# A change to a kernel

A Trainium2 kernel in Tile for eight cores. Each change is traced through the code before it is run; then its result is given, and at the end why.

## The inputs

From the reference program:

~~~python
kernel_name = 'mk_adaln_d1_jaxref_r4_a8c630'
_drawn_inputs = setup_float32
def setup_float32(seed: int=0):
    np.random.seed(seed)
    _w = jnp.asarray
    def _L0_attn_setup():
        import jax, jax.numpy as jnp
        import numpy as np
        B, S, DIM = (2, 512, 256)
        H, DH = (16, 64)
        WIN = 128
        key = jax.random.key(0)
        k1, k2, k3 = jax.random.split(key, 3)
        x = jax.random.normal(k1, (B, S, DIM), dtype=jnp.float32)
        Wqkv = jax.random.normal(k2, (DIM, 3 * H * DH), dtype=jnp.float32) * DIM ** (-0.5)
        Wout = jax.random.normal(k3, (H * DH, DIM), dtype=jnp.float32) * (H * DH) ** (-0.5)
        return {'x': x, 'Wqkv': Wqkv, 'Wout': Wout}
    _L0_attn_in = _L0_attn_setup()
    def _L0_ffn_setup():
        import math
        import jax, jax.numpy as jnp
        import numpy as np
        B, L, D, FF, E, K = (4, 512, 256, 1024, 8, 2)
        CAPACITY_FACTOR = 1.25
        T = B * L
        CAP = math.ceil(CAPACITY_FACTOR * T * K / E)
        key = jax.random.key(0)
        ks = jax.random.split(key, 7)
        return {'h': jax.random.normal(ks[0], (B, L, D), dtype=jnp.float32), 'gate_w': 0.02 * jax.random.normal(ks[1], (E, D), dtype=jnp.float32), 'gate_b': jnp.zeros((E,), dtype=jnp.float32), 'W1': 0.02 * jax.random.normal(ks[2], (E, D, FF), dtype=jnp.float32), 'b1': jnp.zeros((E, FF), dtype=jnp.float32), 'W2': 0.02 * jax.random.normal(ks[3], (E, FF, D), dtype=jnp.float32), 'b2': jnp.zeros((E, D), dtype=jnp.float32)}
    _L0_ffn_in = _L0_ffn_setup()
    _L0_c = _w((lambda *s: np.random.randn(*s).astype(np.float32) * 0.05)(2, 256))
    _L0_wmod = _w((lambda *s: np.random.randn(*s).astype(np.float32) * 0.05)(256, 6 * 256) * 256 ** (-0.5))
    _d = {'L0_attn_x': _L0_attn_in['x'], 'L0_attn_Wqkv': _L0_attn_in['Wqkv'], 'L0_attn_Wout': _L0_attn_in['Wout'], 'L0_ffn_gate_w': _L0_ffn_in['gate_w'], 'L0_ffn_gate_b': _L0_ffn_in['gate_b'], 'L0_ffn_W1': _L0_ffn_in['W1'], 'L0_ffn_b1': _L0_ffn_in['b1'], 'L0_ffn_W2': _L0_ffn_in['W2'], 'L0_ffn_b2': _L0_ffn_in['b2'], 'L0_c': _L0_c, 'L0_wmod': _L0_wmod}
    _x0 = _d['L0_attn_x']
    _d['L0_attn_x'] = jax.random.normal(jax.random.fold_in(jax.random.key(0), 1), (2, 2048, 256), dtype=_x0.dtype)
    del _x0
    return _d
def setup_float32(seed=0):
    import zlib
    import numpy as np
    out = dict(_drawn_inputs(seed))
    spreads = {'L0_ffn_gate_b': (0.0, 0.8), 'L0_ffn_b1': (0.0, 0.8), 'L0_ffn_b2': (0.0, 0.8)}
    factors = {'L0_ffn_gate_w': 5.811, 'L0_ffn_W1': 7.522, 'L0_ffn_W2': 6.024}
    for name, (base, spread) in spreads.items():
        noise = np.random.default_rng([zlib.crc32(name.encode()), seed]).standard_normal(out[name].shape)
        drawn = base * np.exp(spread * noise) if base else spread * noise
        out[name] = jnp.asarray(drawn.astype(out[name].dtype))
    for name, factor in factors.items():
        out[name] = (out[name] * factor).astype(out[name].dtype)
    return out
def setup_inputs():
    return {k: jnp.asarray(v).astype(jnp.bfloat16) for k, v in setup_float32(0).items()}
~~~

## The kernel

This version passes the check below. Parts that the changes do not touch are left out, as marked.

~~~python
import concourse.bass as bass
import concourse.tile as tile
from concourse import mybir
BF = mybir.dt.bfloat16
HF = mybir.dt.float16
F32 = mybir.dt.float32
U32 = mybir.dt.uint32
I32 = mybir.dt.int32
ACTF = mybir.ActivationFunctionType
ALU = mybir.AluOpType
AX = mybir.AxisListType
ENG = mybir.EngineType
# ... lines 13 to 19 left out
def kernel(tc, ins, outs):
# ... lines 21 to 24 left out
    W1, b1, W2, b2 = ins["L0_ffn_W1"], ins["L0_ffn_b1"], ins["L0_ffn_W2"], ins["L0_ffn_b2"]
# ... lines 26 to 29 left out
    with tc.sbuf_pool(name="const", bufs=1) as cp, tc.sbuf_pool(name="work", bufs=2) as wp, \
            tc.psum_pool(name="ps", bufs=1) as pp:
        bufs = {"s": 3, "a": 4, "acc": 1}
        def psum(tag, shape, dt, name):
            return pp.tile(shape, dt, name=name, tag=tag, bufs=bufs[tag])
        nc.scalar.preload_act_table_set("natural_log_exp_and_others")
        x_sb = cp.tile([128, 5, 256], BF, name="x_sb")
# ... lines 37 to 41 left out
        cT = cp.tile([128, 2], BF, name="cT")
        nc.scalar.dma_start(out=cT[:], in_=c[0, :].rearrange("(k p) -> p k", p=128))
        wmod_sb = cp.tile([128, 2, 1536], BF, name="wmod_sb")
        wmod_r = wmod[:, :].rearrange("(k p) e -> p k e", p=128)
        nc.scalar.dma_start(out=wmod_sb[:, :, 0:512], in_=wmod_r[:, :, 0:512])
        wqkv_sb = cp.tile([128, 2, 3072], BF, name="wqkv_sb")
# ... lines 48 to 51 left out
        wout_sb = cp.tile([128, 8, 256], BF, name="wout_sb")
        nc.sync.dma_start(out=wout_sb[:], in_=Wout[:, :].rearrange("(k p) e -> p k e", p=128))
        gw8 = cp.tile([8, 256], BF, name="gw8")
        nc.sync.dma_start(out=gw8[:], in_=gate_w[:, :])
        gbias = cp.tile([128, 8], BF, name="gbias")
# ... lines 57 to 65 stand in the diff
            nc.sync.dma_start(out=w1_sb[:, e], in_=W1[e].rearrange("(k p) f -> p k f", p=128))
            nc.sync.dma_start(out=w2_sb[:, e], in_=W2[e].rearrange("(k p) d -> p k d", p=128))
        order = tc.manual_schedule(engines={ENG.PE, ENG.DVE, ENG.Activation, ENG.Pool})
        order.__enter__()
        wz = cp.tile([128, 512], BF, name="wz")
# ... lines 71 to 80 left out
        nc.gpsimd.affine_select(out=ident[:], in_=ones_f[:], compare_op=ALU.is_equal, fill=0.0, base=0,
                                pattern=[[-1, 128]], channel_multiplier=1)
        ones_b = cp.tile([128, 128], BF, name="ones_b")
        nc.vector.memset(ones_b[:], 1.0)
        tri_b = cp.tile([128, 128], BF, name="tri_b")
        nc.gpsimd.affine_select(out=tri_b[:], in_=ones_b[:], compare_op=ALU.is_ge, fill=0.0, base=0,
# ... lines 87 to 107 left out
        nc.vector.tensor_scalar(out=fmask[:], in0=flag[:], scalar1=-1.0, scalar2=1e30, op0=ALU.add, op1=ALU.mult)
# ... lines 109 to 116 left out
        ident_b = cp.tile([128, 128], BF, name="ident_b")
        nc.vector.tensor_copy(ident_b[:], ident[:])
        ce = cp.tile([128, 2], F32, name="ce")
        nc.scalar.activation(out=ce[:], in_=cT[:], func=ACTF.Exp, scale=-1.0)
        nc.vector.tensor_scalar(out=ce[:], in0=ce[:], scalar1=1.0, scalar2=None, op0=ALU.add)
        nc.vector.reciprocal(out=ce[:], in_=ce[:])
        sc = cp.tile([128, 2], F32, name="sc")
        nc.vector.tensor_tensor(out=sc[:], in0=cT[:], in1=ce[:], op=ALU.mult)
# ... lines 125 to 139 left out
        side = ["a"]
# ... lines 141 to 144 left out
        def gate(g, m):
            shape = list(m.shape)
            sg = wp.tile(shape, F32, name="sg%d" % shape[1], bufs=1)
            nc.vector.tensor_scalar(out=sg[:], in0=m, scalar1=0.0, scalar2=2.0, op0=ALU.is_ge, op1=ALU.mult)
            yield
            mag = wp.tile(shape, F32, name="mag%d" % shape[1], bufs=1)
            nc.vector.scalar_tensor_tensor(out=mag[:], in0=sg[:], scalar=-1.0, in1=m, op0=ALU.add, op1=ALU.mult)
            yield
            nc.vector.tensor_scalar(out=mag[:], in0=mag[:], scalar1=0.25, scalar2=None, op0=ALU.max)
            yield
            nc.vector.scalar_tensor_tensor(out=g, in0=sg[:], scalar=-1.0, in1=mag[:], op0=ALU.add, op1=ALU.mult)
            yield
# ... lines 157 to 165 left out
        def ln1(blocks, between=lambda: None):
# ... lines 167 to 183 left out
            nc.scalar.activation(out=h_n[:, last, :], in_=x_sb[:, last, :], func=ACTF.Identity, scale=rs1[:, last - lo:last - lo + 1],
                                 bias=nmr[:, 0:1])
# ... lines 186 to 205 left out
        def emit(g, n=1000):
            for _ in range(n):
                if next(g, "end") == "end":
                    return
# ... lines 210 to 218 left out
        def v_half(j, hf):
            yield "psum"
            ps = psum(side[0], [128, 512], F32, "vps")
            for k in range(2):
                nc.tensor.matmul(ps[:], lhsT=hT[:, k, j * 128:(j + 1) * 128],
                                 rhs=wqkv_sb[:, k, 2048 + hf * 512:2048 + (hf + 1) * 512], start=(k == 0), stop=(k == 1))
            yield
            dst = v_sb[:, j, hf * 8:hf * 8 + 8, 0:64]
            src = ps[:].rearrange("p (h d) -> p h d", d=64)
            if j == 0 and hf == 0:
                nc.vector.tensor_scalar(out=dst, in0=src, scalar1=flag[:, 0:1], scalar2=None, op0=ALU.mult)
            elif j == 0:
                nc.scalar.activation(out=dst, in_=src, func=ACTF.Identity, scale=flag[:, 0:1])
            elif hf == 0:
                nc.vector.tensor_copy(dst, src)
            else:
                nc.scalar.copy(out=dst, in_=src)
            yield
        def qk_pair(hf, p):
            q0 = 256 * hf
            ps = psum("a", [128, 512], F32, "qps")
# ... lines 240 to 244 left out
            ps = psum("a", [128, 512], F32, "kps")
# ... lines 246 to 292 left out
        def sums_in_range(hf):
# ... lines 294 to 300 left out
            ps = psum("a", [1, 32], F32, "okp")
            nc.tensor.matmul(ps[:], lhsT=one_c[:], rhs=eq[:], start=True, stop=True)
            yield
            ok = wp.tile([1, 1], I32, name="ok")
            nc.vector.tensor_reduce(out=ok[:], in_=ps[:], op=ALU.min, axis=AX.X)
# ... lines 306 to 308 left out
        def attend_safe(hf, acc):
            bank, bank2 = [psum("s", [128, 512], F32, "bank%d" % i) for i in range(2)]
            ss = wp.tile([128, 512], F32, name="ss", tag="ohw", bufs=1)
            ptt = wp.tile([128, 512], HF, name="ptt", tag="ohw2", bufs=1)
            o = wp.tile([128, 2, 128], F32, name="so", tag="yb", bufs=1)
            col = wp.tile([128, 4], F32, name="col", bufs=1)
            mx, rc = col[:, 0:2], col[:, 2:4]
            nc.tensor.matmul(acc[:].rearrange("p a b -> p (a b)"), lhsT=wz[:, 0:128], rhs=wz[:], start=True, stop=True)
            qp = wp.tile([128, 256], HF, name="qp", bufs=1)
            kp = wp.tile([128, 384], HF, name="kp", bufs=1)
            vp = wp.tile([128, 3, 130], HF, name="vp", bufs=1)
            wo = wp.tile([128, 256], HF, name="wo", bufs=1)
            with tc.For_i(0, 8) as p:
# ... lines 322 to 325 left out
                for i in range(2):
# ... lines 327 to 334 left out
                    if kb == 0:
                        nc.vector.tensor_scalar(out=s3[:, :, 0:128], in0=s3[:, :, 0:128], scalar1=fmask[:, 0:1], scalar2=None, op0=ALU.add)
                    for base, sgn in ((-1, 1), (128, -1)):
                        nc.gpsimd.affine_select(out=s3, in_=s3, compare_op=ALU.is_ge, fill=-1e30, base=base,
                                                pattern=[[0, 2], [sgn, 256]], channel_multiplier=-sgn)
                    nc.vector.tensor_reduce(out=mx, in_=s3, op=ALU.max, axis=AX.X)
                    nc.vector.tensor_scalar(out=mx, in0=mx, scalar1=-0.125, scalar2=None, op0=ALU.mult)
                    for h in range(2):
                        nc.scalar.activation(out=s3[:, h, :], in_=s3[:, h, :], func=ACTF.Exp, scale=0.125, bias=mx[:, h:h + 1])
# ... lines 344 to 351 left out
                    nc.vector.reciprocal(out=rc.unsqueeze(2), in_=av[:, :, 64:65])
                    nc.vector.tensor_tensor(out=o[:, i, :].rearrange("p (h d) -> p h d", h=2), in0=av[:, :, 0:64],
                                            in1=rc.unsqueeze(2).to_broadcast([128, 2, 64]), op=ALU.mult)
# ... lines 355 to 358 left out
                    nc.tensor.matmul(acc[:, i, :], lhsT=ptt[:, i * 128:(i + 1) * 128], rhs=wo[:],
                                     start=False, stop=True, skip_group_check=True)
        gwm = cp.tile([128, 2, 8], F32, name="gwm")
        cstB = cp.tile([128, 8], F32, name="cstB")
# ... lines 363 to 368 stand in the diff
        ga_b = cp.tile([128, 256], F32, name="ga_b")
        def prep_ga():
            yield "psum"
            yield from mod_cols(4, 12)
            nc.vector.tensor_scalar(out=cb1[:], in0=modT[:, 4, :], scalar1=1.0, scalar2=None, op0=ALU.add)
            yield "psum"
            gp = psum(side[0], [128, 512], F32, "gp")
            mod_rows(gp, 0, 2)
            mod_rows(gp, 1, 4)
            yield
            nc.vector.tensor_scalar(out=cbR[:], in0=gp[:, 256:512], scalar1=1.0, scalar2=None, op0=ALU.add)
            yield
            yield from gate(ga_b[:], gp[:, 0:256])
        def prep_sb():
            yield "psum"
            gp = psum(side[0], [128, 512], F32, "gp")
            mod_rows(gp, 0, 3)
            yield
            nc.vector.tensor_copy(sbR[:], gp[:, 0:256])
# ... lines 388 to 397 stand in the diff
            nc.vector.tensor_copy(sbB[:], sb.unsqueeze(2).to_broadcast([128, 2, 128]))
            yield "psum"
            ps = psum(side[0], [128, 256], BF, "gwp")
            for k in range(2):
                nc.tensor.transpose(ps[:, k * 8:(k + 1) * 8], gw8[:, k * 128:(k + 1) * 128], ident_b[0:8, 0:8])
            nc.tensor.transpose(ps[:, 128:256], b1n[:], ident_b[:])
            yield
            nc.vector.tensor_copy(gwTf[:].rearrange("p a b -> p (a b)"), ps[:, 0:16])
            yield
            nc.vector.tensor_copy(b1f[:].rearrange("p a b -> p (a b)"), ps[:, 128:192])
            yield
            for k in range(2):
                nc.vector.tensor_scalar(out=gwm[:, k, :], in0=gwTf[:, k, :], scalar1=cb1[:, k:k + 1], scalar2=None, op0=ALU.mult)
            yield "psum"
            ps2 = psum(side[0], [128, 512], F32, "cstp")
            for k in range(2):
                nc.tensor.matmul(ps2[:, 0:8], lhsT=sbB[:, k, :], rhs=gwTf[:, k, :], start=(k == 0), stop=(k == 1))
            for k in range(2):
                nc.tensor.matmul(ps2[:, 8:16], lhsT=ones_f[:], rhs=gwm[:, k, :], start=(k == 0), stop=(k == 1))
            yield
            nc.vector.tensor_tensor(out=cstB[:], in0=ps2[:, 0:8], in1=gbias[:], op=ALU.add)
            nc.vector.tensor_copy(sumB[:], ps2[:, 8:16])
            yield
        x1 = cp.tile([128, 4, 256], F32, name="x1")
        mv2 = cp.tile([128, 4, 2], F32, name="mv2")
        rs2 = cp.tile([128, 4], F32, name="rs2")
        mb2 = cp.tile([128, 4], F32, name="mb2")
        h2b = cp.tile([128, 4, 256], BF, name="h2b")
        lg = cp.tile([128, 4, 8], F32, name="lg")
        def post(hf, acc):
            bl = slice(2 * hf, 2 * hf + 2)
            for i in range(2):
                nc.vector.tensor_tensor(out=x1[:, 2 * hf + i, :], in0=acc[:, i, :], in1=x_sb[:, 1 + 2 * hf + i, :], op=ALU.add)
                yield
            st = wp.tile([128, 2, 6], F32, name="st")
            for i in range(2):
                nc.vector.bn_stats(out=st[:, i, :], in_=x1[:, 2 * hf + i, :])
# ... lines 435 to 439 left out
            for i in range(2):
                for k in range(2):
                    nc.tensor.transpose(tq[:, (2 * i + k) * 128:(2 * i + k + 1) * 128], x1[:, 2 * hf + i, k * 128:(k + 1) * 128], ident[:])
            yield
            nc.scalar.activation(out=rs2[:, bl], in_=mv2[:, bl, 1], func=ACTF.Ln, bias=eps_t[:, 0:1])
            x1T = wp.tile([128, 512], F32, name="x1T", bufs=1)
            nc.scalar.copy(out=x1T[:], in_=tq[:])
            yield
            nc.scalar.activation(out=rs2[:, bl], in_=rs2[:, bl], func=ACTF.Exp, scale=-0.5)
# ... lines 449 to 455 left out
            nc.vector.scalar_tensor_tensor(out=mb2[:, bl], in0=mv2[:, bl, 0], scalar=-1.0, in1=rs2[:, bl], op0=ALU.mult, op1=ALU.mult)
            cs = wp.tile([128, 2, 8], F32, name="cs")
            for i in range(2):
                nc.vector.scalar_tensor_tensor(out=cs[:, i, :], in0=sumB[:], scalar=mb2[:, 2 * hf + i:2 * hf + i + 1], in1=cstB[:], op0=ALU.mult, op1=ALU.add)
            yield
            for i in range(2):
# ... lines 462 to 476 stand in the diff
            yield
        m8 = cp.tile([128, 4, 8], F32, name="m8")
        ix = cp.tile([128, 4, 8], U32, name="ix")
        oh = cp.tile([128, 4, 3, 8], BF, name="oh")
        slot = cp.tile([128, 4, 2], F32, name="slot")
        prb = cp.tile([128, 4, 2], F32, name="prb")
# ... lines 483 to 488 left out
        done = set()
        def routing(hf):
# ... lines 491 to 497 left out
            nc.vector.tensor_tensor(out=oh[:, bl, 0:2, :], in0=ix[:, bl, 0:2].unsqueeze(3).to_broadcast([128, 2, 2, 8]),
                                    in1=iota8[:].unsqueeze(1).unsqueeze(1).to_broadcast([128, 2, 2, 8]), op=ALU.is_equal)
            yield
            nc.vector.tensor_tensor(out=oh[:, bl, 2, :], in0=oh[:, bl, 0, :], in1=oh[:, bl, 1, :], op=ALU.add)
            yield "psum"
            ps = psum("a", [128, 512], F32, "cps")
            f = lambda i: oh[:, 2 * hf + i].rearrange("p c e -> p (c e)")
            nc.tensor.matmul(ps[:, 48:72], lhsT=ones_b[:], rhs=f(0), start=True, stop=False)
            nc.tensor.matmul(ps[:, 48:72], lhsT=ones_b[:], rhs=f(1), start=False, stop=True)
            nc.tensor.matmul(ps[:, 0:24], lhsT=tri_b[:], rhs=f(0), start=True, stop=True)
            nc.tensor.matmul(ps[:, 24:48], lhsT=ones_b[:], rhs=f(0), start=True, stop=False)
            nc.tensor.matmul(ps[:, 24:48], lhsT=tri_b[:], rhs=f(1), start=False, stop=True)
            yield
            cc = cc_[hf]
            nc.vector.tensor_copy(cc[:].rearrange("p i f -> p (i f)"), ps[:, 0:72])
            yield
            n_e = cc[:, 2, 16:24]
            inc = incs[hf] = wp.tile([128, 8], F32, name="inc")
            if hf == 0:
                nc.vector.tensor_scalar(out=nb[0][:, 0, :], in0=n_e, scalar1=1.0, scalar2=None, op0=ALU.max)
# ... lines 518 to 523 stand in the diff
            else:
                nr = wp.tile([128, 8], F32, name="nr", bufs=1)
                m = 8 - E0
                nc.vector.tensor_copy(nr[:, 0:m], n_e[:, E0:8])
                nc.vector.tensor_copy(nr[:, m:8], n_e[:, 0:E0])
                nc.vector.scalar_tensor_tensor(out=nb[1][:, 0, :], in0=n_e, scalar=1.0, in1=n0m[:], op0=ALU.max, op1=ALU.add)
                yield
                nc.vector.tensor_tensor_scan(out=inc[:], data0=nr[:], data1=zero8[:], initial=0.0, op0=ALU.add, op1=ALU.add)
                nc.vector.tensor_tensor(out=nb[1][:, 1, E0:8], in0=inc[:, 0:m], in1=nr[:, 0:m], op=ALU.subtract)
                nc.vector.tensor_tensor(out=nb[1][:, 1, 0:E0], in0=inc[:, m:8], in1=nr[:, m:8], op=ALU.subtract)
                done.add(1)
            yield
        def places(hf):
            bl = slice(2 * hf, 2 * hf + 2)
            cc, inc = cc_[hf], incs[hf]
            nc.vector.tensor_copy(inc[:], nb[hf][:, 1, :])
            yield
            sl = wp.tile([128, 2, 8], F32, name="sl")
            nc.vector.tensor_tensor(out=sl[:], in0=cc[:, 0:2, 16:24], in1=inc[:].unsqueeze(1).to_broadcast([128, 2, 8]), op=ALU.add)
            yield
            sl2 = wp.tile([128, 2, 2, 8], F32, name="sl2")
            nc.vector.tensor_tensor(out=sl2[:], in0=sl[:].unsqueeze(2).to_broadcast([128, 2, 2, 8]), in1=oh[:, bl, 0:2, :], op=ALU.mult)
            yield
            nc.vector.tensor_reduce(out=slot[:, bl, :], in_=sl2[:], op=ALU.add, axis=AX.X)
            yield
        def probs():
            ex = wp.tile([128, 4, 8], F32, name="ex", bufs=1)
            nc.vector.tensor_tensor(out=ex[:], in0=m8[:], in1=m8[:, :, 0:1].to_broadcast([128, 4, 8]), op=ALU.subtract)
            yield
            nc.scalar.activation(out=ex[:], in_=ex[:], func=ACTF.Exp)
            yield
            yield
            se = wp.tile([128, 4, 1], F32, name="se", bufs=1)
            nc.vector.tensor_reduce(out=se[:], in_=ex[:], op=ALU.add, axis=AX.X)
            yield
            nc.vector.reciprocal(out=se[:], in_=se[:])
            yield
            nc.vector.tensor_tensor(out=prb[:], in0=ex[:, :, 0:2], in1=se[:].to_broadcast([128, 4, 2]), op=ALU.mult)
            yield
        ybT = [cp.tile([128, 2, 768], BF, name="ybT%d" % h) for h in range(2)]
# ... lines 564 to 576 left out
        chain = []
        waiting = []
        def fill(psum_ok=True):
            if waiting and not psum_ok:
                return
            waiting.clear()
            while chain:
                try:
                    if next(chain[0]):
                        waiting.append(1)
                    return
                except StopIteration:
                    chain.pop(0)
        late = {}
        jobs = [(0, e) for e in range(E0)] + [(2, e) for e in range(E0, 8)] + [(1, e) for e in range(E0)]
        G = len(jobs)
        class Experts:
# ... lines 594 to 597 left out
            def load(self, hf):
                self.posr[hf] = wp.tile([128, 2, 8], F32, name="posr%d" % hf, bufs=1)
                oh2 = oh[:, 2 * hf:2 * hf + 2, 2, :]
                if hf == 0:
                    nc.vector.tensor_tensor(out=self.posr[0][:], in0=cc_[0][:, 0:2, 16:24], in1=oh2, op=ALU.mult)
                else:
                    p1 = wp.tile([128, 2, 8], F32, name="posq", bufs=1)
                    nc.vector.tensor_tensor(out=p1[:], in0=cc_[1][:, 0:2, 16:24], in1=n0m[:].unsqueeze(1).to_broadcast([128, 2, 8]), op=ALU.add)
                    nc.vector.tensor_tensor(out=self.posr[1][:], in0=p1[:], in1=oh2, op=ALU.mult)
                ld = lambda ap, et, lo, hi: nc.values_load_multi_w_load_instructions(
                    ap, engines=[et], min_val=lo, max_val=hi, skip_runtime_bounds_check_because=why)[1]
                es = slice(0, E0 if hf == 0 else 8)
                self.ns[hf] = {key: ld(nb[hf][0:1, 0, es], engs[key][1], 1, 512) for key in ("dve", "pe", "act")}
                self.base[hf] = ld(nb[hf][0:1, 1, :], ENG.Activation, 0, 512)
                if hf == 1:
                    self.n0 = ld(n0i[0:1, E0:8], ENG.Activation, 0, 256)
            def pick(self, g):
# ... lines 615 to 617 left out
                for key in ("dve", "pe", "act"):
                    eng = engs[key][0]
                    one, step = consts[key]
# ... lines 621 to 633 left out
                for b in ((0, 1), (2, 3), (0, 1, 2, 3))[hf]:
                    wide = 512 if both else 256
                    if both:
                        tag = "h_n" if b < 2 else "hT"
                        if tag not in late:
                            late[tag] = cp.tile([128, 2, 512], BF, name="ohm" + tag, tag=tag)
# ... lines 640 to 645 left out
            def gather(self, g):
                hf, e = jobs[g]
                spe = self.shp["pe", g]
                ohe = self.ohe.pop(g)
                both = hf == 2
                if both:
                    if "xgm" not in late:
                        late["xgm"] = cp.tile([128, 2, 2, 512], BF, name="xgm", tag="wout_sb")
                    xg = late["xgm"][:, g % 2]
                    pss = [psum(tag, [128, 512], F32, "xps")[:] for tag in ("a", "acc")]
                else:
                    xg = wp.tile([128, 2, 256], BF, name="xg", bufs=3)
                    ps = psum("a", [128, 2, 256], F32, "xps")
                    pss = [ps[:, 0, :], ps[:, 1, :]]
                for k in range(2):
                    for i, (b, o) in enumerate(ohe):
                        nc.tensor.matmul(pss[k].shape_from_register(spe), lhsT=h2b[:, b, k * 128:(k + 1) * 128],
                                         rhs=o.shape_from_register(spe), start=(i == 0), stop=(i == len(ohe) - 1))
                if both:
                    sd, sa_ = self.shp["dve", g], self.shp["act", g]
                    nc.vector.tensor_copy(xg[:, 0, :].shape_from_register(sd), pss[0].shape_from_register(sd))
                    nc.scalar.activation(out=xg[:, 1, :].shape_from_register(sa_), in_=pss[1].shape_from_register(sa_), func=ACTF.Identity)
                else:
                    s2 = self.shp["dve2", g]
                    nc.vector.tensor_copy(xg[:].shape_from_register(s2), ps[:].shape_from_register(s2))
                self.xg[g] = xg
            def rest(self, g, i):
                for _ in range(self.rates[jobs[g][0]][i]):
                    fill()
            def mm1(self, g, f0):
                hf, e = jobs[g]
                spe, sact = self.shp["pe", g], self.shp["act", g]
                xg = self.xg[g]
                hm = self.hm.setdefault(g, [])
                if hf == 2:
                    sd = self.shp["dve", g]
                    for f in range(f0, f0 + 4):
                        on_act = f % 2 == 0
                        o = psum("s" if on_act else "a", [128, 512], F32, "hps")
                        for k in range(2):
                            nc.tensor.matmul(o[:].shape_from_register(spe), lhsT=w1_sb[:, e, k, f * 128:(f + 1) * 128],
                                             rhs=xg[:, k, :].shape_from_register(spe), start=(k == 0), stop=(k == 1))
                        if on_act:
                            m = wp.tile([128, 512], BF, name="hw%d" % f, tag="hm%d" % f, bufs=2)
                        else:
                            if "hv" not in late:
                                late["hv"] = cp.tile([128, 2, 4, 512], BF, name="hv", tag="v_sb")
                            m = late["hv"][:, g % 2, f // 2, :]
                        if on_act:
                            nc.scalar.activation(out=m[:].shape_from_register(sact), in_=o[:].shape_from_register(sact),
                                                 func=ACTF.Relu, bias=b1f[:, e, f:f + 1])
                        else:
                            nc.vector.tensor_scalar(out=m.shape_from_register(sd), in0=o[:].shape_from_register(sd),
                                                    scalar1=b1f[:, e, f:f + 1], scalar2=0.0, op0=ALU.add, op1=ALU.max)
                            self.rest(g, f // 2 % 2)
                        hm.append(m[:] if on_act else m)
                    return
                sdve2 = self.shp["dve2", g]
                for f in (f0, f0 + 2):
                    on_act = f == f0
                    o = psum("s" if on_act else "a", [128, 2, 256], F32, "hps")
                    for j in range(2):
                        for k in range(2):
                            nc.tensor.matmul(o[:, j, :].shape_from_register(spe), lhsT=w1_sb[:, e, k, (f + j) * 128:(f + j + 1) * 128],
                                             rhs=xg[:, k, :].shape_from_register(spe), start=(k == 0), stop=(k == 1 and on_act))
                        if not on_act:
                            c0 = e * 8 + f + j
                            nc.tensor.matmul(o[:, j, :].shape_from_register(spe), lhsT=b1n[:],
                                             rhs=ident_b[:, c0:c0 + 1].to_broadcast([128, 256]).shape_from_register(self.shp["pe0", g]),
                                             start=False, stop=True)
                    m = wp.tile([128, 2, 256], BF, name="hm%d" % f, bufs=2)
                    if on_act:
                        for j in range(2):
                            nc.scalar.activation(out=m[:, j, :].shape_from_register(sact), in_=o[:, j, :].shape_from_register(sact),
                                                 func=ACTF.Relu, bias=b1f[:, e, f + j:f + j + 1])
                    else:
                        nc.vector.tensor_scalar(out=m[:].shape_from_register(sdve2), in0=o[:].shape_from_register(sdve2),
                                                scalar1=0.0, scalar2=None, op0=ALU.max)
                    self.rest(g, 0 if on_act else 1)
                    hm += [m[:, 0, :], m[:, 1, :]]
            def y(self, g, k):
                if jobs[g][0] == 2:
                    return ytiles[k][:].rearrange("p a b -> p (a b)")
                return ytiles[g % 2][:, k, :]
            def mm2(self, g, k):
                e = jobs[g][1]
# ... lines 732 to 741 stand in the diff
                    y = self.y(g, k)
                    nc.scalar.copy(out=ybT[0][:, k, bass.ds(self.base[0][e], 256)], in_=y[:, 0:256])
# ... lines 744 to 764 stand in the diff
        every = cp.tile([128, 8, 16], F32, name="every")
        cw = cp.tile([128, 4, 2], F32, name="cw")
        def exchange_counts():
            cnt2 = cp.tile([128, 16], F32, name="cnt2")
            nc.vector.tensor_tensor(out=cnt2[:], in0=cc_[0][:, 2, 0:16], in1=cc_[1][:, 2, 0:16], op=ALU.add)
            with tc.collective(replica_groups=[list(range(8))], shared_outs=[every[:]], sems=1) as cc:
                (recv,) = cc.sems
                inc = cc.remote_dma_broadcast_einops(every[:], cnt2[:], remote_sem=recv, repeat="R p f -> S p R f")
                cc.wait_inc(recv, inc, acquire=[every[:]])
            yield
        def keep_weights():
            base = cp.tile([128, 16], F32, name="base")
            ev2 = cp.tile([128, 16, 8], F32, name="ev2")
            nc.vector.tensor_tensor(out=ev2[:], in0=every[:].rearrange("p r f -> p f r"),
                                    in1=ltm[:].unsqueeze(1).to_broadcast([128, 16, 8]), op=ALU.mult)
            yield
            nc.vector.tensor_reduce(out=base[:], in_=ev2[:], op=ALU.add, axis=AX.X)
            yield
            base1 = cp.tile([128, 16], F32, name="base1")
            nc.vector.tensor_tensor(out=base1[:], in0=base[:], in1=cc_[0][:, 2, 0:16], op=ALU.add)
            pos = cp.tile([128, 4, 16], F32, name="pos")
            for hf, b in ((0, base), (1, base1)):
                nc.vector.tensor_tensor(out=pos[:, 2 * hf:2 * hf + 2, :], in0=cc_[hf][:, 0:2, 0:16],
                                        in1=b[:].unsqueeze(1).to_broadcast([128, 2, 16]), op=ALU.add)
                yield
# ... lines 790 to 798 stand in the diff
            if hf == 0:
                late["ohs"] = cp.tile([128, 2, 2, 2, 512], BF, name="ohs", tag="kT")
            ohs_ = late["ohs"]
            for i in range(2):
                for ch in range(2):
                    nc.gpsimd.tensor_scalar(out=ohs_[:, hf, i, ch, :], in0=iotaS[:], scalar1=slot[:, 2 * hf + i, ch:ch + 1], scalar2=None,
                                            op0=ALU.is_equal)
                    yield
        def diagonals(hf):
            if hf == 0:
                late["diag"] = wp.tile([128, 4, 2, 128], BF, name="diag", tag="ohw", bufs=1)
            diag = late["diag"]
            for i in range(2):
                for ch in range(2):
                    b = 2 * hf + i
                    nc.vector.tensor_scalar(out=diag[:, b, ch, :], in0=ident_b[:], scalar1=cw[:, b, ch:ch + 1], scalar2=None, op0=ALU.mult)
                yield
        def weights(hf):
            ohs_, diag = late["ohs"], late["diag"]
            for j in range(2):
# ... lines 819 to 826 left out
                nc.scalar.copy(out=ohT[hf][:, 2 * j:2 * j + 2, :], in_=wps[:])
                yield
        res = [cp.tile([128, 2, 256], BF, name="res%d" % h) for h in range(2)]
        combined = set()
        def combine(hf):
            yb = wp.tile([128, 4, 256], BF, name="yb", bufs=1)
            for j in range(2):
                yt = psum("a", [128, 2, 256], BF, "ytp")
                for s in range(2):
                    for k in range(2):
                        q = 2 * j + s
                        nc.tensor.transpose(yt[:, s, k * 128:(k + 1) * 128], ybT[hf][:, k, q * 128:(q + 1) * 128], ident_b[:])
                yield
                nc.vector.tensor_tensor(out=yb[:, 2 * j:2 * j + 2, :], in0=yt[:], in1=gb_b[:].unsqueeze(1).to_broadcast([128, 2, 256]), op=ALU.mult)
                yield
# ... lines 842 to 849 stand in the diff
                if i == 1:
                    combined.add(hf)
                yield
        of = out[:, :, :].rearrange("b s d -> (b s) d").rearrange("(r i p) d -> p r i d", r=8, p=128)
        def send(hf, work=()):
            fin = cp.tile([128, 2, 8, 256], BF, name="fin%d" % hf, tag="wqkv_sb" if hf == 0 else "kq")
            with tc.collective(replica_groups=[list(range(8))], shared_outs=[fin[:, 0], fin[:, 1]], sems=2) as cc:
                for w in work:
                    emit(w)
# ... lines 859 to 863 left out
                nc.sync.dma_start(out=of[:, :, 2 * hf + i, :], in_=fin[:, i])
        for j in (1, 2, 0):
            for h in range(2):
                emit(v_half(j, h))
# ... lines 868 to 874 stand in the diff
                    fill(psum_ok or t >= 9 or side[0] == "acc")
            def project(u):
                hf, p = seq[u]
                if p == 0:
                    accs[hf] = psum("acc", [128, 2, 256], F32, "acc")
                attn_proj(p, oTs.pop(u), accs[hf])
            if t + 1 < N:
                qk_pair(*seq[t + 1])
                if t == 11:
                    while chain:
                        fill()
                    project(7)
# ... lines 887 to 892 stand in the diff
                rest()
            if t < N:
                pts[t] = attn_scores(*seq[t])
                rest()
            mid()
            if t - 3 in os_:
                oTs[t - 3] = attn_tr(*seq[t - 3], os_.pop(t - 3))
            if t - 4 in oTs:
                project(t - 4)
            rest(True)
# ... lines 903 to 909 stand in the diff
            at(t, 1 if t < 6 else 2)
            if 2 <= t:
                nc.gpsimd.tensor_tensor(out=woutg[:, t - 2, :], in0=wout_sb[:, t - 2, :], in1=ga_b[:], op=ALU.mult)
        nc.gpsimd.tensor_tensor(out=woutg[:, 7, :], in0=wout_sb[:, 7, :], in1=ga_b[:], op=ALU.mult)
        while chain:
            fill()
        chain.append(sums_in_range(0))
# ... lines 917 to 928 stand in the diff
        y_psum("a")
        at(16, 0)
        ex.pick(2)
        ex.gather(1)
        ex.mm1(0, 0)
        at(17, 0)
# ... lines 935 to 964 stand in the diff
        ex.step(7)
        ex.step(8)
        while chain:
            fill()
        ex.step(9)
        chain.extend([combine(0), diagonals(1), weights(1)])
        for g in range(10, G + 1):
            ex.step(g)
            if g == 11:
                while 0 not in combined:
                    fill()
                send(0)
        while chain:
            fill()
        ex.store(G - 1, 1)
        send(1, [combine(1)])
        order.__exit__(None, None, None)
~~~

## The check

Each version is built for the chip and then run in the instruction-level simulator with its race detector on. The run must end, and the outputs must be finite and agree with the reference within bounds. A version can fail by a data race, a semaphore race, a deadlock, NaN or inf, wrong values, a read of memory that it has not written, or a refusal by the build. The simulator fills memory that was never written with NaN and refuses most reads of bytes that still belong to an earlier tile. Tile gives a tile its slot at its first write; tiles of one tag take their slots in the order in which the code first writes them, while other ready work may be reordered; a deadlock over slots is found when the kernel is built.

## Change 1, to the kernel above

~~~diff
--- before.py
+++ after.py
@@ -57,9 +57,8 @@
         nc.sync.dma_start(out=gbias[:], in_=gate_b[:].rearrange("(o e) -> o e", o=1).to_broadcast([128, 8]))
         b1n = cp.tile([128, 128], BF, name="b1n")
         nc.sync.dma_start(out=b1n[0:64, :], in_=b1[:, :].rearrange("e (f p) -> (e f) p", p=128))
-        b2n = cp.tile([128, 256], BF, name="b2n")
-        nc.gpsimd.memset(b2n[:], 0.0)
-        nc.sync.dma_start(out=b2n[0:8, :], in_=b2[:, :])
+        b2n = cp.tile([8, 256], BF, name="b2n")
+        nc.sync.dma_start(out=b2n[:], in_=b2[:, :])
         w1_sb = cp.tile([128, 8, 2, 1024], BF, name="w1_sb")
         w2_sb = cp.tile([128, 8, 8, 256], BF, name="w2_sb")
         for e in range(8):
@@ -363,6 +362,8 @@
         sumB = cp.tile([128, 8], F32, name="sumB")
         b1f = cp.tile([128, 8, 8], F32, name="b1f")
         gb_b = cp.tile([128, 256], F32, name="gb_b")
+        b2g = cp.tile([8, 256], BF, name="b2g")
+        w8T = cp.tile([8, 4, 128], BF, name="w8T")
         cbR = cp.tile([128, 256], F32, name="cbR")
         sbR = cp.tile([128, 256], F32, name="sbR")
         woutg = cp.tile([128, 8, 256], HF, name="woutg")
@@ -388,10 +389,18 @@
             yield
         def prep_gb():
             yield "psum"
-            gp = psum(side[0], [128, 512], F32, "gp")
+            gp = psum("a", [128, 512], F32, "gp")
             mod_rows(gp, 0, 5)
-            yield
-            yield from gate(gb_b[:], gp[:, 0:256])
+            m = wp.tile([128, 256], F32, name="gbm", tag="mag256", bufs=1)
+            nc.vector.tensor_copy(m[:], gp[:, 0:256])
+            sg = wp.tile([128, 256], F32, name="gbs", tag="sg256", bufs=1)
+            nc.gpsimd.tensor_scalar(out=sg[:], in0=m[:], scalar1=0.0, scalar2=2.0, op0=ALU.is_ge, op1=ALU.mult)
+            nc.gpsimd.tensor_scalar(out=sg[:], in0=sg[:], scalar1=-1.0, scalar2=None, op0=ALU.add)
+            nc.gpsimd.tensor_tensor(out=m[:], in0=m[:], in1=sg[:], op=ALU.mult)
+            nc.gpsimd.tensor_scalar(out=m[:], in0=m[:], scalar1=0.25, scalar2=None, op0=ALU.max)
+            nc.gpsimd.tensor_tensor(out=gb_b[:], in0=m[:], in1=sg[:], op=ALU.mult)
+            nc.gpsimd.tensor_tensor(out=b2g[:], in0=b2n[:], in1=gb_b[0:8, :], op=ALU.mult)
+            yield
         def prep_gate():
             gwTf = wp.tile([128, 2, 8], F32, name="gwTf", bufs=1)
             sbB = wp.tile([128, 2, 128], F32, name="sbB", bufs=1)
@@ -462,15 +471,19 @@
                 nc.vector.scalar_tensor_tensor(out=lg[:, 2 * hf + i, :], in0=lp[:, i * 8:i * 8 + 8], scalar=rs2[:, 2 * hf + i:2 * hf + i + 1],
                                                in1=cs[:, i, :], op0=ALU.mult, op1=ALU.add)
             yield
-        def modulate(i, on_dve):
+        def modulate(i, how):
             hm_ = wp.tile([128, 256], F32, name="hmod", bufs=2)
-            if on_dve:
+            if how == "dve":
                 nc.vector.scalar_tensor_tensor(out=hm_[:], in0=x1[:, i, :], scalar=mv2[:, i, 0:1], in1=cbR[:], op0=ALU.subtract, op1=ALU.mult)
                 yield
                 nc.vector.scalar_tensor_tensor(out=h2b[:, i, :], in0=hm_[:], scalar=rs2[:, i:i + 1], in1=sbR[:], op0=ALU.mult, op1=ALU.add)
             else:
-                nc.scalar.activation(out=hm_[:], in_=x1[:, i, :], func=ACTF.Identity, scale=rs2[:, i:i + 1], bias=mb2[:, i:i + 1])
-                yield
+                if how == "act":
+                    nc.scalar.activation(out=hm_[:], in_=x1[:, i, :], func=ACTF.Identity, scale=rs2[:, i:i + 1], bias=mb2[:, i:i + 1])
+                    yield
+                else:
+                    nc.gpsimd.tensor_scalar(out=hm_[:], in0=x1[:, i, :], scalar1=rs2[:, i:i + 1], scalar2=mb2[:, i:i + 1],
+                                            op0=ALU.mult, op1=ALU.add)
                 nc.gpsimd.tensor_tensor(out=hm_[:], in0=hm_[:], in1=cbR[:], op=ALU.mult)
                 yield
                 nc.gpsimd.tensor_tensor(out=h2b[:, i, :], in0=hm_[:], in1=sbR[:], op=ALU.add)
@@ -518,6 +531,7 @@
                 nc.vector.tensor_tensor_scan(out=inc[:], data0=n_e, data1=zero8[:], initial=0.0, op0=ALU.add, op1=ALU.add)
                 yield
                 nc.vector.tensor_tensor(out=nb[0][:, 1, :], in0=inc[:], in1=n_e, op=ALU.subtract)
+                done.add(0)
                 yield
                 nc.vector.tensor_copy(n0m[:, E0:8], n_e[:, E0:8])
                 nc.vector.tensor_copy(n0i[:], n_e)
@@ -732,10 +746,7 @@
                 spe, hm, y = self.shp["pe", g], self.hm[g], self.y(g, k)
                 for f in range(8):
                     nc.tensor.matmul(y.shape_from_register(spe), lhsT=w2_sb[:, e, f, k * 128:(k + 1) * 128],
-                                     rhs=hm[f].shape_from_register(spe), start=(f == 0), stop=False)
-                nc.tensor.matmul(y.shape_from_register(spe), lhsT=b2n[:, k * 128:(k + 1) * 128],
-                                 rhs=ident_b[:, e:e + 1].to_broadcast([128, y.shape[1]]).shape_from_register(self.shp["pe0", g]),
-                                 start=False, stop=True)
+                                     rhs=hm[f].shape_from_register(spe), start=(f == 0), stop=(f == 7))
             def store(self, g, k):
                 hf, e = jobs[g]
                 if hf == 2:
@@ -744,21 +755,21 @@
                     nc.scalar.copy(out=ybT[1][:, k, bass.ds(self.base[1][e], 256)], in_=y[:, bass.ds(self.n0[e - E0], 256)])
                 elif k == 1:
                     nc.scalar.copy(out=ybT[hf][:, :, bass.ds(self.base[hf][e], 256)], in_=ytiles[g % 2][:])
-            def step(self, g, mid=(), pick=True):
-                if g + 2 < G and pick:
+            def step(self, g, mid=lambda: None, late=lambda: None, ahead=True):
+                if g + 2 < G and ahead:
                     self.pick(g + 2)
-                if g + 1 < G:
+                if g + 1 < G and ahead:
                     self.gather(g + 1)
                 if g < G:
                     self.mm1(g, 0)
-                for m in mid:
-                    m()
+                mid()
                 if 0 <= g - 2:
                     self.store(g - 2, 1)
                 if 0 <= g - 1:
                     self.mm2(g - 1, 0)
                 if g < G:
                     self.mm1(g, 4)
+                late()
                 if 0 <= g - 1:
                     self.store(g - 1, 0)
                     self.mm2(g - 1, 1)
@@ -790,9 +801,19 @@
             nc.vector.scalar_tensor_tensor(out=pos[:], in0=pos[:], scalar=CAP, in1=oh[:, :, 0:2, :].rearrange("p i c e -> p i (c e)"),
                                            op0=ALU.is_le, op1=ALU.mult)
             yield
+            nc.vector.tensor_tensor(out=pos[:].rearrange("p i (c e) -> p (i c) e", c=2), in0=pos[:].rearrange("p i (c e) -> p (i c) e", c=2),
+                                    in1=prb[:].rearrange("p i c -> p (i c)").unsqueeze(2).to_broadcast([128, 8, 8]), op=ALU.mult)
+            yield
             nc.vector.tensor_reduce(out=cw[:], in_=pos[:].rearrange("p i (c e) -> p i c e", c=2), op=ALU.add, axis=AX.X)
             yield
-            nc.vector.tensor_tensor(out=cw[:], in0=cw[:], in1=prb[:], op=ALU.mult)
+            w8 = cp.tile([128, 4, 8], BF, name="w8")
+            nc.vector.tensor_tensor(out=w8[:], in0=pos[:, :, 0:8], in1=pos[:, :, 8:16], op=ALU.add)
+            yield "psum"
+            ps = psum("a", [8, 4, 128], BF, "w8p")
+            for b in range(4):
+                nc.tensor.transpose(ps[:, b, :], w8[:, b, :], ident_b[:])
+            yield
+            nc.vector.tensor_copy(w8T[:], ps[:])
             yield
         ohT = [cp.tile([128, 4, 256], BF, name="ohT%d" % h) for h in range(2)]
         def slots(hf):
@@ -842,8 +863,9 @@
             yield
             for i in range(2):
                 ps = psum("a", [128, 256], F32, "fps")
+                nc.tensor.matmul(ps[:], lhsT=w8T[:, 2 * hf + i, :], rhs=b2g[:], start=True, stop=False)
                 for s in range(4):
-                    nc.tensor.matmul(ps[:], lhsT=ohT[hf][:, s, i * 128:(i + 1) * 128], rhs=yb[:, s, :], start=(s == 0), stop=(s == 3))
+                    nc.tensor.matmul(ps[:], lhsT=ohT[hf][:, s, i * 128:(i + 1) * 128], rhs=yb[:, s, :], start=False, stop=(s == 3))
                 yield
                 yield
                 nc.vector.tensor_tensor(out=res[hf][:, i, :], in0=ps[:], in1=x1[:, 2 * hf + i, :], op=ALU.add)
@@ -868,7 +890,7 @@
         seq = [(hf, p) for hf in range(2) for p in range(8)]
         pts, os_, oTs, accs = {}, {}, {}, {}
         N = len(seq)
-        def at(t, n, mid=lambda: None):
+        def at(t, n, mid=lambda: None, first=lambda: None):
             ns = [n] * 4 if isinstance(n, int) else list(n)
             def rest(psum_ok=False):
                 for _ in range(ns.pop(0)):
@@ -887,6 +909,7 @@
                     with tc.If(oks[0] < 128, preferred_fallthrough_block=True):
                         attend_safe(0, accs[0])
                     chain.extend([post(0, accs[0]), routing(0)])
+                first()
                 rest(True)
             if t - 2 in pts:
                 os_[t - 2] = attn_av(*seq[t - 2], pts.pop(t - 2))
@@ -903,7 +926,7 @@
         ex = Experts(((2, 2), (2, 2), (1, 1)))
         qk_pair(0, 0)
         side[0] = "acc"
-        chain.extend([prep_ga(), ln1((3, 4)), v_half(3, 0), v_half(3, 1), v_half(4, 0), v_half(4, 1), prep_gate(), prep_sb()])
+        chain.extend([prep_ga(), ln1((3, 4)), v_half(3, 0), v_half(3, 1), v_half(4, 0), v_half(4, 1), prep_gate(), prep_sb(), prep_gb()])
         for t in range(9):
             if t == 4:
                 side[0] = "a"
@@ -917,12 +940,19 @@
         at(9, (0, 0, 0, 1))
         at(10, (1, 1, 1, 0))
         at(11, (2, 0, 1, 3))
-        m0, m1 = modulate(0, False), modulate(1, True)
+        m0, m1 = modulate(0, "act"), modulate(1, "dve")
         at(12, (1, 1, 0, 2))
         emit(m1, 1)
-        at(13, (2, 1, 1, 1), lambda: emit(m0, 2))
-        at(14, (1, 1, 1, 1), lambda: emit(m0))
-        at(15, (0, 0, 0), lambda: (emit(m1), ex.load(0), ex.pick(0), ex.pick(1)))
+        at(13, (2, 1, 1, 1), first=lambda: emit(m0, 2))
+        emit(m0)
+        at(14, (0, 0, 1, 3))
+        def start():
+            emit(m1)
+            ex.load(0)
+            ex.pick(0)
+            ex.pick(1)
+        at(15, (0, 0, 0), start)
+        assert 0 in done
         while chain:
             fill()
         ex.gather(0)
@@ -935,30 +965,39 @@
         g1 = sums_in_range(1)
         emit(g1, 2)
         ex.mm1(0, 4)
-        emit(g1, 1)
         at(18, 0)
-        emit(g1, 1)
+        emit(g1, 2)
         def guard():
             at(19, 0)
             emit(g1)
             with tc.If(oks[1] < 128, preferred_fallthrough_block=True):
                 attend_safe(1, accs[1])
-            chain.extend([post(1, accs[1]), routing(1), modulate(2, True), modulate(3, True)])
+            chain.extend([post(1, accs[1]), routing(1)])
             fill()
             fill()
-        ex.step(1, [guard])
+        ex.step(1, guard)
+        fill()
         y_psum("a")
-        ex.step(2, pick=False)
-        while 1 not in done:
-            fill()
-        ex.load(1)
-        while chain:
-            fill()
-        ex.pick(4)
-        chain.extend([places(0), places(1), probs(), exchange_counts(), slots(0), slots(1), prep_gb()])
-        ex.step(3)
-        for g in range(4, 7):
-            ex.step(g)
+        ms = []
+        def norm():
+            ms.extend([modulate(2, "pool"), modulate(3, "act")])
+            emit(ms[0])
+            emit(ms[1])
+        ex.gather(3)
+        ex.step(2, norm, ahead=False)
+        def merge():
+            while 1 not in done:
+                fill()
+            ex.load(1)
+            ex.pick(4)
+            ex.pick(5)
+        ex.step(3, merge, lambda: ex.gather(4), ahead=False)
+        chain.extend([exchange_counts(), places(0), places(1), probs()])
+        ex.step(4)
+        emit(slots(0))
+        emit(slots(1))
+        ex.step(5)
+        ex.step(6)
         while chain:
             fill()
         chain.extend([keep_weights(), diagonals(0), weights(0)])
~~~

### Trace

1. Hunks in order.
 - b2n: shrinks to [8,256], memset dropped.
 - New cp tiles b2g [8,256] and w8T [8,4,128].
 - prep_gb: psum tag "a", wp tags mag256/sg256, work moved to Pool; moved early in the chain.
 - modulate: gains a "pool" form.
 - routing(0): `done.add(0)`.
 - mm2: bias matmul dropped, stop moves to f == 7.
 - step: new signature with `mid`, `late`, `ahead`.
 - keep_weights: weights multiplied into pos, w8 transposed through tag "a" into w8T.
 - combine: one extra matmul with w8T and b2g.
 - at: `first` hook.
 - Main sequence: reordered around steps 1 to 6, with slots(0) and slots(1) emitted directly after step 4.

2. b2n. All eight partitions are filled by `nc.sync.dma_start(out=b2n[:], in_=b2[:, :])`. The only remaining reader is the b2g multiply, on partitions 0 to 7. With the K=128 matmul gone, the zero rows have no reader.

3. prep_gb. gp sits in PSUM and is read only by `nc.vector.tensor_copy(m[:], gp[:, 0:256])`. Every Pool instruction then works on SBUF tiles m, sg, gb_b, b2n and b2g, so the Trainium skill's rule that GpSimd cannot touch PSUM is kept. The sign arithmetic equals gate: sg becomes ±1, m·sg is |m|, max with 0.25, times sg. Each Pool instruction stays on its own partitions, with Tile tracking the tiles.

4. mm2. Eight matmuls, start at f=0 and stop at f=7: a complete group. Is the bias still counted once? combine now adds w8T.T @ b2g, where w8 sums the two kept choice weights per expert, and b2g is b2·gate. Formerly (y+b2)·gate was weighted by cw; algebraically the same, so dropping b2 from y is balanced.

5. keep_weights shapes. pos [128,4,16] viewed as [128,8,8], prb as [128,8,1] broadcast to [128,8,8]: equal. cw is the sum over e of the product, matching the old cw·prb. The transpose of w8[:, b, :] (128×8, BF) gives [8,128] BF in a BF PSUM tile; 4·128·2 = 1024 bytes, inside one bank. b2g and w8T both have 8 partitions for the K=8 matmul. The new group in combine starts on this matmul and stops at s=3.

6. modulate "pool" and norm. Does norm read rs2 and mb2 after post(1) has written them? Fills between the extension in guard and norm: 2 in guard, 4 in mm1(1,4), 1 after step 1, 4 in mm1(2,0), so 11 before the mid hook. The visible part of post reaches mb2 after the two x1 yields and a few more; lines 435-439 and 449-455 are left out, so its exact count cannot be formed. Nothing printed shows a shortfall.

7. `assert 0 in done`. After the extension in at(11), fills are 2+0+1+3, then 4, 5 and 4: 19 calls. Parts of routing and post are left out, so this remains uncounted.

8. merge in step 3. It fills until `done.add(1)`, then load(1), pick(4), pick(5). routing(1) still holds one trailing yield; mm1(3,4) gives further fills, which drain it. With E0 = 4 (pick(4) waits for load(1), as job 4 is the first merged one), step 3 is hf 0 and rates (2,2) apply. The chain is empty before the next extension.

9. The next extension:
 `chain.extend([exchange_counts(), places(0), places(1), probs()])`
 `ex.step(4)`
 `emit(slots(0))`
 `emit(slots(1))`.
 slots reads `scalar1=slot[:, 2 * hf + i, ch:ch + 1]`. The only printed writer is the last operation of places: `nc.vector.tensor_reduce(out=slot[:, bl, :], ...)`. Are places(0) and places(1) both run that far by the end of step 4?

10. Count the fills in step 4. Job 4 has hf 2. mm1 loops f over f0..f0+3 and calls `self.rest(g, f // 2 % 2)` only for odd f: twice per mm1, each `range(rates[2][i])` = 1 fill. Two mm1 calls give 4 fills. gather, mm2, store and step itself are printed and contain no fill; mid and late are the empty defaults. pick has left-out lines, but its printed ones make no fill either.

11. Run them.
 - Fill 1: exchange_counts to its only yield.
 - Fill 2: exchange_counts ends and is popped; places(0) runs the inc copy and yields.
 - Fill 3: sl.
 - Fill 4: sl2.
 The reduce into slot[:, 0:2] would need fill 5, and places(1)'s reduce fill 9.

12. Does a different E0 rescue it? Were job 4 of hf 0, rates (2,2) would give 2·2·2 = 8 fills. That reaches fill 8, places(1)'s sl2; slot[:, 2:4] is still unwritten when slots(1) runs. So no rate in `((2, 2), (2, 2), (1, 1))` reaches nine.

13. Does anything order the read after the write? emit drives the generator at once, so the four Pool tensor_scalar instructions of slots(0) are traced before the tensor_reduce that writes slot. Dependencies come from access history in code order; the later reduce becomes a write after a read. `order` is a manual schedule that includes Pool and DVE. Before the change, slots(0) and slots(1) sat behind places in the same chain, which guaranteed the order; that is the guard that disappeared. slot is a cp tile made by `slot = cp.tile([128, 4, 2], F32, name="slot")`, and no printed line fills it earlier.

14. Remaining places. keep_weights and diagonals come after `while chain: fill()`, so prb and every are written by then. weights uses ohs, already spoiled.

15. Ranking. The read of slot before its first write is certain on every schedule and precedes any use of the final weights. The bytes are unwritten, so the forecast is a read of never-written memory. NaN downstream would be its consequence, and a build refusal of such a read is a smaller possibility.

Verdict before the run: it reads memory that it has not written, or goes out of bounds (chance of passing: 6 in 100).

### Result

The version read memory that it had not written, or went out of bounds.

~~~text
concourse.bass_interp.WorkerFailure: Worker process crashed during simulation: 6 (exit code 1)
Worker 6 raised RuntimeError: Attempt to read data for sbuf tensor slot_293 (id: 71) accessed memory that's uninitialized
~~~

## Trying a fix

Steps 9 to 13 found it: `slot_293` is the cp tile `slot`, which worker 6 reads in `slots(0)` before the reduce of `places(0)`. A repair must finish both `places` before either `emit(slots(...))`; draining the chain there depends on no fill count. `slots` is emitted nowhere else.

~~~diff
--- before.py
+++ after.py
@@ -995,4 +995,6 @@
         chain.extend([exchange_counts(), places(0), places(1), probs()])
         ex.step(4)
+        while chain:
+            fill()
         emit(slots(0))
         emit(slots(1))
~~~

Draining after step 4 traces both reduces into `slot` first, so the Pool reads wait for them. The drained generators take no PSUM tile and add no storage; the old loop after step 6 merely finds an empty chain. The Pool reads of `rs2` and `mb2` in `norm` stand earlier in the Pool queue than the failing read. What remains is the part after `slots`: the new `w8T` path and `combine`, never yet run to the end, and value bounds. Chance of passing: 86 in 100.

The patched version passed the check.

The run confirms that draining the chain before `slots` cures the fault and that the rest runs to the end; it was not run on a chip. It gives up spreading the rest of `places` and `probs` over steps 5 and 6, and `probs` need not come first. "Must finish both `places` before either" is too strong: `slots(0)` reads `slot[:, 2 * hf + i, ch:ch + 1]`, columns that `places(0)` alone writes.

## Why change 1 failed

The rule that decides comes from the code and the message: a read emitted before its producer gets no dependency on it, and the simulator refuses most reads of unwritten bytes, this one included. Before the change `slots` stood behind both `places` in one chain, so both reduces were emitted first at whatever fill count. A chip would be harmed too (not run): the code would compare `iotaS` with leftover bytes and build wrong one-hots.

The trace in hindsight. Steps 10 and 11 decided it, by counting four fills against the five and nine that the two reduces need; the recount agrees. Step 8 took E0 = 4, whose definition is left out; step 12 covers the other case, with 8 fills against 9, which would still leave `slot[:, 2:4]` unwritten for `slots(1)`. Step 9 rested on printed writers only, and the message settles that no left-out line fills those bytes earlier. Steps 6 and 7 stayed uncounted because parts of `post` and `routing` are left out; the patched version keeps those lines, so the pass settles them for the simulator. Step 15 named NaN downstream as the consequence, which does not follow: `is_equal` gives 0 or 1 even when `slot` holds NaN, so without the refusal the one-hots would be wrong but not NaN.

To carry over. When a generator's work is taken out of a fill-driven chain and emitted directly, make sure that the writes it reads are emitted first: drain the producers there, or count the fills given before that point against the yields that the producers need before those writes.
